# A change to a kernel

A Trainium2 kernel in Tile for eight cores. Each change is traced through the code before it is run; then its result is given, and at the end why.

## The inputs

From the reference program:

~~~python
kernel_name = 'mk_vit_tower_d1_tok_img1024_r4_2f1231'
~~~

The reference program's inputs, by name, type and shape, before any split over the cores:

~~~text
x: bfloat16 [16, 3, 96, 96]
L0_tok_W: bfloat16 [256, 768]
L0_tok_b: bfloat16 [256]
L0_tok_cls_token: bfloat16 [1, 1, 256]
L0_tok_pos_embedding: bfloat16 [1, 37, 256]
L0_attn_Wq: bfloat16 [256, 1024]
L0_attn_Wk: bfloat16 [256, 512]
L0_attn_Wv: bfloat16 [256, 512]
L0_attn_Wo: bfloat16 [1024, 256]
L0_ffn_shared_up: bfloat16 [2, 128, 256]
L0_ffn_shared_down: bfloat16 [2, 256, 128]
L0_ffn_routed_up: bfloat16 [16, 128, 256]
L0_ffn_routed_down: bfloat16 [16, 256, 128]
L0_ffn_router_w: bfloat16 [16, 256]
~~~

## The kernel

This version passes the check below.

~~~python
import numpy as np
import ml_dtypes
from concourse import mybir
BF = mybir.dt.bfloat16
F32 = mybir.dt.float32
AF = mybir.ActivationFunctionType
ALU = mybir.AluOpType
AX = mybir.AxisListType
ET = mybir.EngineType
NB, T, D = 2, 37, 128
NT = NB * T
NH, NKV = 8, 4
E = 256
R8 = ("core_a", "core_b", "hbm")
def input_shard_spec():
    return {
        "x": (R8, None, None, None),
        "L0_ffn_routed_up": (R8, None, None),
        "L0_ffn_routed_down": (R8, None, None),
    }
def _constants():
    c = np.zeros((128, 4 * NT), np.float32)
    inv = 1.0 / 10000.0 ** (np.arange(0, D, 2, dtype=np.float32) / D)
    pos = np.tile(np.arange(T, dtype=np.float32), NB)
    ang = np.outer(np.concatenate([inv, inv]), pos)
    quarter = float(D) ** -0.25
    c[:, 0:NT] = np.cos(ang) * quarter
    sign = np.where(np.arange(D) < D // 2, -1.0, 1.0)[:, None]
    c[:, NT:2 * NT] = np.sin(ang) * sign * quarter
    t = np.arange(NT)
    ok = (t[:, None] // T == t[None, :] // T) & (t[None, :] <= t[:, None])
    c[:NT, 2 * NT:3 * NT] = np.where(ok, 0.0, -1e30)
    s = t % T
    sel = np.zeros((128, NT), np.float32)
    sel[s, t] = 1.0
    sel[T, s == 0] = 1.0
    sel[T + 1, s > 0] = 1.0
    c[:, 3 * NT:] = sel
    return c.astype(ml_dtypes.bfloat16)
def kernel(tc, ins, outs):
    nc = tc.nc
    consts = nc.inline_tensor(_constants(), name="vit_consts")
    x = ins["x"]
    out_rows = outs[0][:, :, :].rearrange("(r b) s f -> (b s) r f", r=8)
    with tc.sbuf_pool(name="w", bufs=1) as wp, tc.sbuf_pool(name="a", bufs=1) as ap, \
            tc.psum_pool(name="hp", bufs=1) as hpool, tc.psum_pool(name="tp", bufs=2) as tpool, \
            tc.psum_pool(name="ps", bufs=4) as pp:
        ident_t = ap.tile([128, 128], BF, name="ident")
        nc.gpsimd.memset(ident_t[:], 1.0)
        nc.gpsimd.affine_select(ident_t[:], ident_t[:], pattern=[[-1, 128]], compare_op=ALU.is_equal, fill=0.0, base=0, channel_multiplier=1)
        ident = ident_t[:]
        Wz = ap.tile([128, 256], BF, name="Wz")
        nc.vector.memset(Wz[:], 0.0)
        R = wp.tile([128, E], BF, name="R")
        nc.vector.memset(R[:], 0.0)
        RW = wp.tile([128, E], BF, name="RW")
        nc.vector.memset(RW[:], 0.0)
        epsb = ap.tile([NT, 1], F32, name="epsb")
        nc.vector.memset(epsb[:], 1e-5)
        ones = ap.tile([NT, 128], BF, name="ones")
        nc.vector.memset(ones[:], 1.0)
        XT = ap.tile([128, 2, 3, NT], BF, name="XT")
        nc.vector.memset(XT[:], 0.0)
        Xr = ap.tile([128, 2, 6, 8, 16], BF, name="Xr")
        nc.vector.memset(Xr[:], 0.0)
        X = wp.tile([36, 1536], BF, name="X")
        nc.sync.dma_start(out=X[:], in_=x[:, :, :, :].rearrange("b c (hp p) w -> (b c hp) (p w)", hp=6))
        W = [wp.tile([128, 2, 256], BF, name=f"W{c}") for c in range(3)]
        Wd = ins["L0_tok_W"][:, :].rearrange("(a p) d -> p a d", p=128)
        for c in range(3):
            (nc.scalar, nc.sync)[c % 2].dma_start(out=W[c][:], in_=Wd[:, :, c * 256:(c + 1) * 256])
        nc.gpsimd.dma_start(out=R[0:T, :], in_=ins["L0_tok_pos_embedding"][0, :, :])
        nc.gpsimd.dma_start(out=R[T:T + 1, :], in_=ins["L0_tok_cls_token"][0, :, :])
        nc.gpsimd.dma_start(out=R[T + 1:T + 2, :], in_=ins["L0_tok_b"][:].rearrange("(o e) -> o e", o=1))
        C = wp.tile([128, 4 * NT], BF, name="C")
        nc.sync.dma_start(out=C[:], in_=consts[:, :])
        Wk = wp.tile([128, 2, 512], BF, name="Wk")
        nc.sync.dma_start(out=Wk[:], in_=ins["L0_attn_Wk"][:, :].rearrange("(a p) d -> p a d", p=128))
        Wq = [wp.tile([128, 2, 512], BF, name=f"Wq{i}") for i in range(2)]
        Wqd = ins["L0_attn_Wq"][:, :].rearrange("(a p) d -> p a d", p=128)
        nc.sync.dma_start(out=Wq[0][:], in_=Wqd[:, :, 0:512])
        oU = wp.tile([128, 2, 256], BF, name="oU")
        nc.sync.dma_start(out=oU[:], in_=ins["L0_ffn_routed_up"][:, :, :].rearrange("r e h -> e r h"))
        nc.sync.dma_start(out=Wq[1][:], in_=Wqd[:, :, 512:1024])
        oD = wp.tile([128, 2, 256], BF, name="oD")
        nc.sync.dma_start(out=oD[:], in_=ins["L0_ffn_routed_down"][:, :, :].rearrange("r (p two) e -> p r (two e)", two=2))
        Wv = wp.tile([128, 2, 512], BF, name="Wv")
        nc.sync.dma_start(out=Wv[:], in_=ins["L0_attn_Wv"][:, :].rearrange("(a p) d -> p a d", p=128))
        nc.gpsimd.dma_start(out=RW[0:16, :], in_=ins["L0_ffn_router_w"][:, :])
        sU = wp.tile([128, 2, 256], BF, name="sU")
        nc.sync.dma_start(out=sU[:], in_=ins["L0_ffn_shared_up"][:, :, :].rearrange("r e h -> e r h"))
        sD = wp.tile([128, 2, 256], BF, name="sD")
        nc.sync.dma_start(out=sD[:], in_=ins["L0_ffn_shared_down"][:, :, :].rearrange("r (p two) e -> p r (two e)", two=2))
        Wo = wp.tile([128, 8, 256], BF, name="Wo")
        nc.sync.dma_start(out=Wo[:], in_=ins["L0_attn_Wo"][:, :].rearrange("(a p) d -> p a d", p=128))
        cs = C[:, 0:2 * NT].rearrange("p (k t) -> p k t", k=2).unsqueeze(2).to_broadcast([128, 2, 3, NT])
        mask = C[0:NT, 2 * NT:3 * NT].unsqueeze(1).to_broadcast([NT, 4, NT])
        sel = C[:, 3 * NT:4 * NT]
        UT = ap.tile([128, 8, 2, 2, 128], BF, name="UT")
        DT = ap.tile([128, 8, 2, 2, 128], BF, name="DT")
        every = ap.tile([NT, 8, E], BF, name="every")
        cc_scope = tc.collective(replica_groups=[list(range(8))], shared_outs=[UT[:], DT[:], every[:]], sems=3)
        cc = cc_scope.__enter__()
        semU, semD, semG = cc.sems
        sched = tc.manual_schedule(engines={ET.PE, ET.DVE, ET.Activation})
        sched.__enter__()
        nc.scalar.preload_act_table_set("natural_log_exp_and_others")
        H = hpool.tile([NT, E], F32, name="H")
        scratch = hpool.tile([128, 256], F32, name="scratch")
        def warm(n, cols=256):
            for _ in range(n):
                nc.tensor.matmul(scratch[:, 0:cols], lhsT=Wz[:, 0:128], rhs=Wz[:, 0:cols], start=True, stop=True)
        warm(10)
        Xv = X[:].rearrange("q (hf p w c) -> q hf p w c", hf=2, p=8, w=6)
        for hf in range(2):
            nc.vector.tensor_copy(Xr[0:36, hf].rearrange("q w p c -> q p w c"), Xv[:, hf])
        WT = ap.tile([128, 6, 256], BF, name="WT")
        def w_transposes(c):
            pw = tpool.tile([128, 2, 256], BF, name="pw", tag="tp")
            for hf in range(2):
                for eh in range(2):
                    nc.tensor.transpose(pw[:, hf, eh * 128:(eh + 1) * 128], W[c][:, eh, hf * 128:(hf + 1) * 128], ident)
            return pw
        pX = pp.tile([128, 2, 3, 2, 6, 6], BF, name="pX", tag="ps")
        def x_transposes(hf):
            for w in range(6):
                nc.tensor.transpose(pX[:, hf, :, :, w, :].rearrange("p c b h -> p b c h"), Xr[:, hf, w].rearrange("q p c -> q (p c)"), ident[:, 0:36])
        def x_evac(hf):
            nc.vector.tensor_copy(
                XT[:, hf].rearrange("p c (b t) -> p (c b) t", b=2)[:, :, 1:T].rearrange("p g (h w) -> p g h w", w=6),
                pX[:, hf].rearrange("p c b w h -> p (c b) h w"))
        def embed(k, first=False, last=False):
            nc.tensor.matmul(H[:], lhsT=XT[:, k % 2, k // 2, :], rhs=WT[:, k, :], start=first, stop=last, skip_group_check=True)
        x_transposes(0)
        pw0 = w_transposes(0)
        nc.scalar.copy(WT[:, 0:2, :], pw0[:])
        x_transposes(1)
        x_evac(0)
        pw1 = w_transposes(1)
        x_evac(1)
        nc.scalar.copy(WT[:, 2:4, :], pw1[:])
        pw2 = w_transposes(2)
        nc.vector.tensor_copy(WT[:, 4:6, :], pw2[:])
        embed(0, first=True)
        embed(1)
        embed(2)
        embed(3)
        nc.tensor.matmul(H[:], lhsT=sel, rhs=R[:], start=False, stop=False, skip_group_check=True)
        embed(4)
        embed(5, last=True)
        def layernorm(n, during_rstd, during_center):
            st = ap.tile([NT, 6], F32, name=f"st{n}")
            nc.vector.bn_stats(st[:], H[:])
            mv = ap.tile([NT, 2], F32, name=f"mv{n}")
            nc.vector.bn_aggr(mv[:], st[:])
            lv = ap.tile([NT, 1], F32, name=f"lv{n}")
            nc.scalar.activation(lv[:], mv[:, 1:2], AF.Ln, bias=epsb[:])
            rs = ap.tile([NT, 1], F32, name=f"rs{n}")
            nc.scalar.activation(rs[:], lv[:], AF.Exp, scale=-0.5)
            hc = ap.tile([NT, E], BF, name=f"hc{n}")
            nc.vector.tensor_scalar_sub(hc[:], H[:], mv[:, 0:1])
            during_rstd()
            dg = ap.tile([NT, NT], BF, name=f"dg{n}")
            nc.vector.tensor_scalar_mul(dg[:], ident[0:NT, 0:NT], rs[:])
            during_center()
            pt = pp.tile([128, 2, NT], F32, name=f"pt{n}", tag="ps")
            for c in range(2):
                nc.tensor.matmul(pt[:, c, :], lhsT=hc[:, c * 128:(c + 1) * 128], rhs=dg[:], start=True, stop=True)
            xT = ap.tile([128, 2, NT], BF, name=f"xT{n}")
            nc.scalar.copy(xT[:], pt[:])
            return xT
        def t_expert(src):
            pw = tpool.tile([128, 2, 2, 128], BF, name="pw", tag="tp")
            for r in range(2):
                for c in range(2):
                    nc.tensor.transpose(pw[:, r, c, :], src[:, r, c * 128:(c + 1) * 128], ident)
            return pw
        def rot(i, src):
            t = ap.tile([128, 2, 4, 2, 64], BF, name=f"rot{i}")
            v = src[:].rearrange("p a (h two d) -> p (a h) two d", two=2, d=64)
            tv = t[:].rearrange("p a h two d -> p (a h) two d")
            for s in range(2):
                nc.vector.tensor_copy(tv[:, :, s, :], v[:, :, 1 - s, :])
            return t[:].rearrange("p a h two d -> p a h (two d)")
        rots = []
        UTm = ap.tile([128, 2, 2, 128], BF, name="UTm")
        DTm = ap.tile([128, 2, 2, 128], BF, name="DTm")
        def ln1_fill():
            rots.append(rot(0, Wk))
        def ln1_fill2():
            rots.append(rot(1, Wq[0]))
            warm(3)
            pwU = t_expert(oU)
            nc.scalar.copy(UTm[:], pwU[:])
            warm(3)
        xT = layernorm(1, ln1_fill, ln1_fill2)
        rk, rq = rots[0], [rots[1], rot(2, Wq[1])]
        cc.remote_dma_broadcast_einops(UT[:].rearrange("p R a b c -> p R (a b c)"), UTm[:].rearrange("p a b c -> p (a b c)"), remote_sem=semU, repeat="R p f -> S p R f")
        ORDER = [(0, 1, 4), (5, 6, 7), (2, 3, 8), (9, 10, 11)]
        def head_w(hh):
            if hh < 4:
                return Wk[:].rearrange("p a (h d) -> p a h d", h=4)[:, :, hh], rk[:, :, hh]
            q, j = divmod(hh - 4, 4)
            return Wq[q][:].rearrange("p a (h d) -> p a h d", h=4)[:, :, j], rq[q][:, :, j]
        def qk(g):
            ps = pp.tile([128, 2, 3, NT], F32, name="pqk", tag="ps")
            for j, hh in enumerate(ORDER[g]):
                for r, wt in enumerate(head_w(hh)):
                    for c in range(2):
                        nc.tensor.matmul(ps[:, r, j, :], lhsT=wt[:, c, :], rhs=xT[:, c, :], start=c == 0, stop=c == 1)
            return ps
        def rope(g, ps):
            ab = ap.tile([128, 2, 3, NT], BF, name=f"ab{g}")
            nc.vector.tensor_tensor(ab[:], ps[:], cs, op=ALU.mult)
            return ab
        def kadd(g, ab):
            K = ap.tile([128, 2, NT], BF, name=f"K{g}")
            nc.gpsimd.tensor_tensor(K[:], ab[:, 0, 0:2], ab[:, 1, 0:2], op=ALU.add)
            return K
        def scores(g, abk, abq, K):
            S = pp.tile([NT, 4, NT], F32, name="S", tag="ps")
            nc.tensor.matmul(S[:], lhsT=ident[0:NT, 0:NT], rhs=mask, start=True, stop=False, skip_group_check=True)
            for j in range(4):
                a = abk[:, :, 2] if j == 0 else abq[:, :, j - 1]
                for r in range(2):
                    nc.tensor.matmul(S[:, j, :], lhsT=a[:, r], rhs=K[:, j // 2, :], start=False, stop=r == 1, skip_group_check=True)
            return S
        def softmax_max(g, S):
            nmx = ap.tile([NT, 4], F32, name=f"nmx{g}")
            nc.vector.tensor_reduce(nmx[:], S[:], axis=AX.X, op=ALU.max, negate=True)
            return nmx
        def softmax_exp(g, S, nmx):
            P = ap.tile([NT, 4, NT], BF, name=f"P{g}")
            for j in range(4):
                nc.scalar.activation(P[:, j], S[:, j], AF.Exp, bias=nmx[:, j:j + 1])
            return P
        def p_transpose(g, P):
            pP = pp.tile([NT, 4, NT], BF, name="pP", tag="ps")
            for j in range(4):
                nc.tensor.transpose(pP[:, j, :], P[:, j, :], ident[0:NT, 0:NT])
            PT = ap.tile([NT, 4, NT], BF, name=f"PT{g}")
            nc.vector.tensor_copy(PT[:], pP[:])
            return PT
        OT = ap.tile([128, NH, NT], BF, name="OT")
        def attend(g, PT):
            pR = pp.tile([128, 4, NT], F32, name="pR", tag="ps")
            nc.tensor.matmul(pR[:], lhsT=ones[:], rhs=PT[:], start=True, stop=True)
            pO = pp.tile([128, 4, NT], F32, name="pO", tag="ps")
            for j in range(2):
                kv = g * 2 + j
                nc.tensor.matmul(pO[:, 2 * j:2 * j + 2, :], lhsT=V[:, kv * 128:(kv + 1) * 128], rhs=PT[:, 2 * j:2 * j + 2, :], start=True, stop=True)
            return pR, pO
        def normalize(g, pR, pO):
            rc = ap.tile([128, 4, NT], F32, name=f"rc{g}")
            nc.vector.reciprocal(rc[:], pR[:])
            nc.vector.tensor_tensor(OT[:, g * 4:g * 4 + 4, :], pO[:], rc[:], op=ALU.mult)
        pA = qk(0)
        abA = rope(0, pA)
        KA = kadd(0, abA)
        pB = qk(1)
        abB = rope(1, pB)
        pwD = t_expert(oD)
        nc.scalar.copy(DTm[:], pwD[:])
        pC = qk(2)
        abC = rope(2, pC)
        KC = kadd(1, abC)
        cc.remote_dma_broadcast_einops(DT[:].rearrange("p R a b c -> p R (a b c)"), DTm[:].rearrange("p a b c -> p (a b c)"), remote_sem=semD, repeat="R p f -> S p R f")
        pv = pp.tile([NT, 512], F32, name="pv", tag="ps")
        for c in range(2):
            nc.tensor.matmul(pv[:], lhsT=xT[:, c, :], rhs=Wv[:, c, :], start=c == 0, stop=c == 1)
        V = ap.tile([NT, 512], BF, name="V")
        nc.scalar.copy(V[:], pv[:])
        S0 = scores(0, abA, abB, KA)
        nm0 = softmax_max(0, S0)
        pD = qk(3)
        abD = rope(3, pD)
        P0 = softmax_exp(0, S0, nm0)
        pwS = t_expert(sU)
        sUT = ap.tile([128, 2, 2, 128], BF, name="sUT")
        S1 = scores(1, abC, abD, KC)
        PT0 = p_transpose(0, P0)
        nm1 = softmax_max(1, S1)
        pR0, pO0 = attend(0, PT0)
        P1 = softmax_exp(1, S1, nm1)
        normalize(0, pR0, pO0)
        nc.scalar.copy(sUT[:], pwS[:])
        warm(2)
        pwS2 = t_expert(sD)
        for h in range(4):
            nc.tensor.matmul(H[:], lhsT=OT[:, h, :], rhs=Wo[:, h, :], start=False, stop=False, skip_group_check=True)
        PT1 = p_transpose(1, P1)
        sDT = ap.tile([128, 2, 2, 128], BF, name="sDT")
        nc.scalar.copy(sDT[:], pwS2[:])
        pr = tpool.tile([128, 2, 16], BF, name="pr", tag="tp")
        for c in range(2):
            nc.tensor.transpose(pr[:, c, :], RW[:, c * 128:(c + 1) * 128], ident[:, 0:16])
        RT = ap.tile([128, 2, 16], BF, name="RT")
        nc.scalar.copy(RT[:], pr[:])
        pR1, pO1 = attend(1, PT1)
        normalize(1, pR1, pO1)
        warm(5)
        for h in range(4, 8):
            nc.tensor.matmul(H[:], lhsT=OT[:, h, :], rhs=Wo[:, h, :], start=False, stop=h == NH - 1, skip_group_check=True)
        x2 = layernorm(2, lambda: None, lambda: warm(14))
        cc.wait_inc(semU, 16, acquire=[UT[:]])
        cc.wait_inc(semD, 16, acquire=[DT[:]])
        pl = pp.tile([NT, 16], F32, name="pl", tag="ps")
        for c in range(2):
            nc.tensor.matmul(pl[:], lhsT=x2[:, c, :], rhs=RT[:, c, :], start=c == 0, stop=c == 1)
        def up_w(e):
            return sUT[:, e - 16] if e >= 16 else UT[:, e // 2, e % 2]
        def down_w(e):
            return sDT[:, e - 16] if e >= 16 else DT[:, e // 2, e % 2]
        pu = []
        def up(g):
            p = pp.tile([128, 6, NT], F32, name="pu", tag="ps")
            for j in range(6):
                for c in range(2):
                    nc.tensor.matmul(p[:, j, :], lhsT=up_w(g * 6 + j)[:, c, :], rhs=x2[:, c, :], start=c == 0, stop=c == 1)
            pu.append(p)
        nm = ap.tile([NT, 1], F32, name="nm")
        nc.vector.tensor_reduce(nm[:], pl[:], axis=AX.X, op=ALU.max, negate=True)
        ex = ap.tile([NT, 16], F32, name="ex")
        nc.scalar.activation(ex[:], pl[:], AF.Exp, bias=nm[:])
        nc.scalar.preload_act_table(AF.Gelu)
        L = ap.tile([NT, 16], F32, name="L")
        nc.vector.tensor_copy(L[:], pl[:])
        m8 = ap.tile([NT, 8], F32, name="m8")
        nc.vector.max(m8[:], L[:])
        up(0)
        up(1)
        se = ap.tile([NT, 1], F32, name="se")
        nc.vector.reduce_sum(se[:], ex[:], axis=AX.X)
        g1 = ap.tile([NT, 16], F32, name="g1")
        nc.vector.scalar_tensor_tensor(g1[:], L[:], m8[:, 3:4], ex[:], op0=ALU.is_ge, op1=ALU.mult)
        rse = ap.tile([NT, 1], F32, name="rse")
        nc.vector.reciprocal(rse[:], se[:])
        gt = ap.tile([NT, 16], BF, name="gt")
        nc.vector.tensor_scalar_mul(gt[:], g1[:], rse[:])
        pg = [tpool.tile([128, 12, NT], BF, name="pga", tag="tp"), tpool.tile([128, 4, NT], BF, name="pgb", tag="tp")]
        def gate_ap(e):
            return pg[0][:, e] if e < 12 else pg[1][:, e - 12]
        for e in range(16):
            nc.tensor.transpose(gate_ap(e), gt[:, e:e + 1].to_broadcast([NT, 128]), ident[0:NT, 0:NT])
        up(2)
        Hp = H[:].rearrange("t (p two) -> t two p", two=2)
        act = [ap.tile([128, 6, NT], BF, name=f"act{g}") for g in range(3)]
        ag = [ap.tile([128, 6, NT], BF, name=f"ag{g}") for g in range(3)]
        def gelu(g, lo=0, hi=6):
            nc.scalar.activation(act[g][:, lo:hi], pu[g][:, lo:hi], AF.Gelu)
        def gate_mul(g):
            n = 4 if g == 2 else 6
            src = pg[1][:] if g == 2 else pg[0][:, g * 6:g * 6 + 6]
            nc.vector.tensor_tensor(ag[g][:, 0:n], src, act[g][:, 0:n], op=ALU.mult)
        def down(e, last=False):
            g, j = divmod(e, 6)
            lhs = act[g] if e >= 16 else ag[g]
            nc.tensor.matmul(Hp, lhsT=lhs[:, j, :], rhs=down_w(e), start=False, stop=last, skip_group_check=True)
        warm(6)
        gelu(0)
        gate_mul(0)
        gelu(1)
        for e in range(6):
            down(e)
        gate_mul(1)
        gelu(2, 0, 4)
        gelu(2, 4, 6)
        gate_mul(2)
        for e in range(6, 12):
            down(e)
        for e in (12, 13, 14, 15, 16):
            down(e)
        down(17, last=True)
        mine = ap.tile([NT, E], BF, name="mine")
        nc.scalar.copy(mine[:, 0:128], H[:, 0:128])
        nc.vector.tensor_copy(mine[:, 128:256], H[:, 128:256])
        sched.__exit__(None, None, None)
        cc.remote_dma_broadcast_einops(every[:], mine[:], remote_sem=semG, repeat="R p f -> S p R f")
        cc.wait_inc(semG, 16, acquire=[every[:]])
        cc_scope.__exit__(None, None, None)
        nc.sync.dma_start(out=out_rows, in_=every[:])
~~~

## The check

Each version is built for the chip and then run in the instruction-level simulator with its race detector on. The run must end, and the outputs must be finite and agree with the reference within bounds. A version can fail by a data race, a semaphore race, a deadlock, NaN or inf, wrong values, a read of memory that it has not written, or a refusal by the build. The simulator fills memory that was never written with NaN and refuses most reads of bytes that still belong to an earlier tile. Tile gives a tile its slot at its first write; tiles of one tag take their slots in the order in which the code first writes them, while other ready work may be reordered; a deadlock over slots is found when the kernel is built.

## Change 1, to the kernel above

~~~diff
--- before.py
+++ after.py
@@ -45,6 +45,7 @@
     with tc.sbuf_pool(name="w", bufs=1) as wp, tc.sbuf_pool(name="a", bufs=1) as ap, \
             tc.psum_pool(name="hp", bufs=1) as hpool, tc.psum_pool(name="tp", bufs=2) as tpool, \
             tc.psum_pool(name="ps", bufs=4) as pp:
+        nc.scalar.preload_act_table_set("natural_log_exp_and_others")
         ident_t = ap.tile([128, 128], BF, name="ident")
         nc.gpsimd.memset(ident_t[:], 1.0)
         nc.gpsimd.affine_select(ident_t[:], ident_t[:], pattern=[[-1, 128]], compare_op=ALU.is_equal, fill=0.0, base=0, channel_multiplier=1)
@@ -53,46 +54,44 @@
         nc.vector.memset(Wz[:], 0.0)
         R = wp.tile([128, E], BF, name="R")
         nc.vector.memset(R[:], 0.0)
+        Xr = ap.tile([128, 2, 6, 8, 16], BF, name="Xr")
+        nc.vector.memset(Xr[:], 0.0)
+        XT = ap.tile([128, 2, 3, NT], BF, name="XT")
+        nc.vector.memset(XT[:], 0.0)
         RW = wp.tile([128, E], BF, name="RW")
-        nc.vector.memset(RW[:], 0.0)
+        nc.gpsimd.memset(RW[:], 0.0)
         epsb = ap.tile([NT, 1], F32, name="epsb")
         nc.vector.memset(epsb[:], 1e-5)
-        ones = ap.tile([NT, 128], BF, name="ones")
-        nc.vector.memset(ones[:], 1.0)
-        XT = ap.tile([128, 2, 3, NT], BF, name="XT")
-        nc.vector.memset(XT[:], 0.0)
-        Xr = ap.tile([128, 2, 6, 8, 16], BF, name="Xr")
-        nc.vector.memset(Xr[:], 0.0)
         X = wp.tile([36, 1536], BF, name="X")
         nc.sync.dma_start(out=X[:], in_=x[:, :, :, :].rearrange("b c (hp p) w -> (b c hp) (p w)", hp=6))
         W = [wp.tile([128, 2, 256], BF, name=f"W{c}") for c in range(3)]
         Wd = ins["L0_tok_W"][:, :].rearrange("(a p) d -> p a d", p=128)
         for c in range(3):
             (nc.scalar, nc.sync)[c % 2].dma_start(out=W[c][:], in_=Wd[:, :, c * 256:(c + 1) * 256])
-        nc.gpsimd.dma_start(out=R[0:T, :], in_=ins["L0_tok_pos_embedding"][0, :, :])
-        nc.gpsimd.dma_start(out=R[T:T + 1, :], in_=ins["L0_tok_cls_token"][0, :, :])
-        nc.gpsimd.dma_start(out=R[T + 1:T + 2, :], in_=ins["L0_tok_b"][:].rearrange("(o e) -> o e", o=1))
         C = wp.tile([128, 4 * NT], BF, name="C")
-        nc.sync.dma_start(out=C[:], in_=consts[:, :])
+        nc.sync.dma_start(out=R[0:T, :], in_=ins["L0_tok_pos_embedding"][0, :, :])
+        nc.scalar.dma_start(out=R[T:T + 1, :], in_=ins["L0_tok_cls_token"][0, :, :])
+        nc.sync.dma_start(out=R[T + 1:T + 2, :], in_=ins["L0_tok_b"][:].rearrange("(o e) -> o e", o=1))
+        nc.scalar.dma_start(out=C[:], in_=consts[:, :])
         Wk = wp.tile([128, 2, 512], BF, name="Wk")
         nc.sync.dma_start(out=Wk[:], in_=ins["L0_attn_Wk"][:, :].rearrange("(a p) d -> p a d", p=128))
+        oU = wp.tile([128, 2, 256], BF, name="oU")
+        nc.sync.dma_start(out=oU[:], in_=ins["L0_ffn_routed_up"][:, :, :].rearrange("r e h -> e r h"))
         Wq = [wp.tile([128, 2, 512], BF, name=f"Wq{i}") for i in range(2)]
         Wqd = ins["L0_attn_Wq"][:, :].rearrange("(a p) d -> p a d", p=128)
         nc.sync.dma_start(out=Wq[0][:], in_=Wqd[:, :, 0:512])
-        oU = wp.tile([128, 2, 256], BF, name="oU")
-        nc.sync.dma_start(out=oU[:], in_=ins["L0_ffn_routed_up"][:, :, :].rearrange("r e h -> e r h"))
         nc.sync.dma_start(out=Wq[1][:], in_=Wqd[:, :, 512:1024])
         oD = wp.tile([128, 2, 256], BF, name="oD")
         nc.sync.dma_start(out=oD[:], in_=ins["L0_ffn_routed_down"][:, :, :].rearrange("r (p two) e -> p r (two e)", two=2))
         Wv = wp.tile([128, 2, 512], BF, name="Wv")
         nc.sync.dma_start(out=Wv[:], in_=ins["L0_attn_Wv"][:, :].rearrange("(a p) d -> p a d", p=128))
-        nc.gpsimd.dma_start(out=RW[0:16, :], in_=ins["L0_ffn_router_w"][:, :])
+        Wo = wp.tile([128, 8, 256], BF, name="Wo")
+        nc.sync.dma_start(out=Wo[:], in_=ins["L0_attn_Wo"][:, :].rearrange("(a p) d -> p a d", p=128))
+        nc.sync.dma_start(out=RW[0:16, :], in_=ins["L0_ffn_router_w"][:, :])
         sU = wp.tile([128, 2, 256], BF, name="sU")
         nc.sync.dma_start(out=sU[:], in_=ins["L0_ffn_shared_up"][:, :, :].rearrange("r e h -> e r h"))
         sD = wp.tile([128, 2, 256], BF, name="sD")
         nc.sync.dma_start(out=sD[:], in_=ins["L0_ffn_shared_down"][:, :, :].rearrange("r (p two) e -> p r (two e)", two=2))
-        Wo = wp.tile([128, 8, 256], BF, name="Wo")
-        nc.sync.dma_start(out=Wo[:], in_=ins["L0_attn_Wo"][:, :].rearrange("(a p) d -> p a d", p=128))
         cs = C[:, 0:2 * NT].rearrange("p (k t) -> p k t", k=2).unsqueeze(2).to_broadcast([128, 2, 3, NT])
         mask = C[0:NT, 2 * NT:3 * NT].unsqueeze(1).to_broadcast([NT, 4, NT])
         sel = C[:, 3 * NT:4 * NT]
@@ -104,7 +103,6 @@
         semU, semD, semG = cc.sems
         sched = tc.manual_schedule(engines={ET.PE, ET.DVE, ET.Activation})
         sched.__enter__()
-        nc.scalar.preload_act_table_set("natural_log_exp_and_others")
         H = hpool.tile([NT, E], F32, name="H")
         scratch = hpool.tile([128, 256], F32, name="scratch")
         def warm(n, cols=256):
@@ -136,13 +134,14 @@
         nc.scalar.copy(WT[:, 0:2, :], pw0[:])
         x_transposes(1)
         x_evac(0)
+        x_evac(1)
         pw1 = w_transposes(1)
-        x_evac(1)
-        nc.scalar.copy(WT[:, 2:4, :], pw1[:])
-        pw2 = w_transposes(2)
-        nc.vector.tensor_copy(WT[:, 4:6, :], pw2[:])
+        nc.vector.tensor_copy(WT[:, 2:4, :], pw1[:])
         embed(0, first=True)
         embed(1)
+        pw2 = w_transposes(2)
+        nc.scalar.copy(WT[:, 4, :], pw2[:, 0])
+        nc.vector.tensor_copy(WT[:, 5, :], pw2[:, 1])
         embed(2)
         embed(3)
         nc.tensor.matmul(H[:], lhsT=sel, rhs=R[:], start=False, stop=False, skip_group_check=True)
@@ -175,26 +174,26 @@
                 for c in range(2):
                     nc.tensor.transpose(pw[:, r, c, :], src[:, r, c * 128:(c + 1) * 128], ident)
             return pw
-        def rot(i, src):
+        def rot(i, src, eng):
             t = ap.tile([128, 2, 4, 2, 64], BF, name=f"rot{i}")
             v = src[:].rearrange("p a (h two d) -> p (a h) two d", two=2, d=64)
             tv = t[:].rearrange("p a h two d -> p (a h) two d")
             for s in range(2):
-                nc.vector.tensor_copy(tv[:, :, s, :], v[:, :, 1 - s, :])
+                eng.tensor_copy(tv[:, :, s, :], v[:, :, 1 - s, :])
             return t[:].rearrange("p a h two d -> p a h (two d)")
         rots = []
         UTm = ap.tile([128, 2, 2, 128], BF, name="UTm")
         DTm = ap.tile([128, 2, 2, 128], BF, name="DTm")
-        def ln1_fill():
-            rots.append(rot(0, Wk))
-        def ln1_fill2():
-            rots.append(rot(1, Wq[0]))
-            warm(3)
-            pwU = t_expert(oU)
+        rk = rot(0, Wk, nc.gpsimd)
+        rq = [None, None]
+        warm(4)
+        pwU = t_expert(oU)
+        def ln1_center():
+            rq[0] = rot(1, Wq[0], nc.vector)
             nc.scalar.copy(UTm[:], pwU[:])
-            warm(3)
-        xT = layernorm(1, ln1_fill, ln1_fill2)
-        rk, rq = rots[0], [rots[1], rot(2, Wq[1])]
+            warm(8)
+        xT = layernorm(1, lambda: None, ln1_center)
+        rq[1] = rot(2, Wq[1], nc.vector)
         cc.remote_dma_broadcast_einops(UT[:].rearrange("p R a b c -> p R (a b c)"), UTm[:].rearrange("p a b c -> p (a b c)"), remote_sem=semU, repeat="R p f -> S p R f")
         ORDER = [(0, 1, 4), (5, 6, 7), (2, 3, 8), (9, 10, 11)]
         def head_w(hh):
@@ -213,6 +212,10 @@
             ab = ap.tile([128, 2, 3, NT], BF, name=f"ab{g}")
             nc.vector.tensor_tensor(ab[:], ps[:], cs, op=ALU.mult)
             return ab
+        def drain(g, ps):
+            raw = ap.tile([128, 2, 3, NT], BF, name=f"raw{g}")
+            nc.scalar.copy(raw[:], ps[:])
+            return raw
         def kadd(g, ab):
             K = ap.tile([128, 2, NT], BF, name=f"K{g}")
             nc.gpsimd.tensor_tensor(K[:], ab[:, 0, 0:2], ab[:, 1, 0:2], op=ALU.add)
@@ -234,26 +237,34 @@
             for j in range(4):
                 nc.scalar.activation(P[:, j], S[:, j], AF.Exp, bias=nmx[:, j:j + 1])
             return P
+        def softmax_inverse(g, P):
+            sm = ap.tile([NT, 4], F32, name=f"sm{g}")
+            for j in range(2):
+                nc.vector.reduce_sum(sm[:, 2 * j:2 * j + 2], P[:, 2 * j:2 * j + 2], axis=AX.X)
+            ri = ap.tile([NT, 4], BF, name=f"ri{g}")
+            with nc.allow_low_precision("softmax weights are rounded to bf16"):
+                nc.vector.reciprocal(ri[:], sm[:])
+            return ri
         def p_transpose(g, P):
             pP = pp.tile([NT, 4, NT], BF, name="pP", tag="ps")
             for j in range(4):
                 nc.tensor.transpose(pP[:, j, :], P[:, j, :], ident[0:NT, 0:NT])
-            PT = ap.tile([NT, 4, NT], BF, name=f"PT{g}")
-            nc.vector.tensor_copy(PT[:], pP[:])
-            return PT
+            return pP
         OT = ap.tile([128, NH, NT], BF, name="OT")
         def attend(g, PT):
-            pR = pp.tile([128, 4, NT], F32, name="pR", tag="ps")
-            nc.tensor.matmul(pR[:], lhsT=ones[:], rhs=PT[:], start=True, stop=True)
             pO = pp.tile([128, 4, NT], F32, name="pO", tag="ps")
             for j in range(2):
                 kv = g * 2 + j
                 nc.tensor.matmul(pO[:, 2 * j:2 * j + 2, :], lhsT=V[:, kv * 128:(kv + 1) * 128], rhs=PT[:, 2 * j:2 * j + 2, :], start=True, stop=True)
-            return pR, pO
-        def normalize(g, pR, pO):
-            rc = ap.tile([128, 4, NT], F32, name=f"rc{g}")
-            nc.vector.reciprocal(rc[:], pR[:])
-            nc.vector.tensor_tensor(OT[:, g * 4:g * 4 + 4, :], pO[:], rc[:], op=ALU.mult)
+            return pO
+        def spread(g, ri):
+            pR = tpool.tile([128, 4, NT], BF, name="pR", tag="tp")
+            for j in range(4):
+                nc.tensor.transpose(pR[:, j, :], ri[:, j:j + 1].to_broadcast([NT, 128]), ident[0:NT, 0:NT])
+            return pR
+        def project(g):
+            for h in range(4 * g, 4 * g + 4):
+                nc.tensor.matmul(H[:], lhsT=OT[:, h, :], rhs=Wo[:, h, :], start=False, stop=h == NH - 1, skip_group_check=True)
         pA = qk(0)
         abA = rope(0, pA)
         KA = kadd(0, abA)
@@ -262,9 +273,12 @@
         pwD = t_expert(oD)
         nc.scalar.copy(DTm[:], pwD[:])
         pC = qk(2)
-        abC = rope(2, pC)
+        rawC = drain(2, pC)
+        abC = rope(2, rawC)
         KC = kadd(1, abC)
         cc.remote_dma_broadcast_einops(DT[:].rearrange("p R a b c -> p R (a b c)"), DTm[:].rearrange("p a b c -> p (a b c)"), remote_sem=semD, repeat="R p f -> S p R f")
+        pD = qk(3)
+        rawD = drain(3, pD)
         pv = pp.tile([NT, 512], F32, name="pv", tag="ps")
         for c in range(2):
             nc.tensor.matmul(pv[:], lhsT=xT[:, c, :], rhs=Wv[:, c, :], start=c == 0, stop=c == 1)
@@ -272,41 +286,53 @@
         nc.scalar.copy(V[:], pv[:])
         S0 = scores(0, abA, abB, KA)
         nm0 = softmax_max(0, S0)
-        pD = qk(3)
-        abD = rope(3, pD)
+        abD = rope(3, rawD)
         P0 = softmax_exp(0, S0, nm0)
+        S1 = scores(1, abC, abD, KC)
+        warm(2)
+        nm1 = softmax_max(1, S1)
+        ri0 = softmax_inverse(0, P0)
+        pP0 = p_transpose(0, P0)
+        PT0 = ap.tile([NT, 4, NT], BF, name="PT0")
+        nc.vector.tensor_copy(PT0[:], pP0[:])
+        pO0 = attend(0, PT0)
+        pR0 = spread(0, ri0)
+        P1 = softmax_exp(1, S1, nm1)
+        Rb0 = ap.tile([128, 4, NT], BF, name="Rb0")
+        nc.vector.tensor_copy(Rb0[:], pR0[:])
+        nc.vector.tensor_tensor(OT[:, 0:4, :], pO0[:], Rb0[:], op=ALU.mult)
+        warm(2)
+        pP1 = p_transpose(1, P1)
+        PT1 = ap.tile([NT, 4, NT], BF, name="PT1")
+        nc.scalar.copy(PT1[:], pP1[:])
+        ri1 = softmax_inverse(1, P1)
+        project(0)
+        pO1 = attend(1, PT1)
+        pR1 = spread(1, ri1)
+        Rb1 = ap.tile([128, 4, NT], BF, name="Rb1")
+        nc.scalar.copy(Rb1[:], pR1[:])
+        nc.vector.tensor_tensor(OT[:, 4:8, :], pO1[:], Rb1[:], op=ALU.mult)
         pwS = t_expert(sU)
         sUT = ap.tile([128, 2, 2, 128], BF, name="sUT")
-        S1 = scores(1, abC, abD, KC)
-        PT0 = p_transpose(0, P0)
-        nm1 = softmax_max(1, S1)
-        pR0, pO0 = attend(0, PT0)
-        P1 = softmax_exp(1, S1, nm1)
-        normalize(0, pR0, pO0)
         nc.scalar.copy(sUT[:], pwS[:])
-        warm(2)
-        pwS2 = t_expert(sD)
-        for h in range(4):
-            nc.tensor.matmul(H[:], lhsT=OT[:, h, :], rhs=Wo[:, h, :], start=False, stop=False, skip_group_check=True)
-        PT1 = p_transpose(1, P1)
+        project(1)
         sDT = ap.tile([128, 2, 2, 128], BF, name="sDT")
-        nc.scalar.copy(sDT[:], pwS2[:])
-        pr = tpool.tile([128, 2, 16], BF, name="pr", tag="tp")
-        for c in range(2):
-            nc.tensor.transpose(pr[:, c, :], RW[:, c * 128:(c + 1) * 128], ident[:, 0:16])
         RT = ap.tile([128, 2, 16], BF, name="RT")
-        nc.scalar.copy(RT[:], pr[:])
-        pR1, pO1 = attend(1, PT1)
-        normalize(1, pR1, pO1)
-        warm(5)
-        for h in range(4, 8):
-            nc.tensor.matmul(H[:], lhsT=OT[:, h, :], rhs=Wo[:, h, :], start=False, stop=h == NH - 1, skip_group_check=True)
-        x2 = layernorm(2, lambda: None, lambda: warm(14))
+        def ln2_center():
+            pwS2 = t_expert(sD)
+            pr = tpool.tile([128, 2, 16], BF, name="pr", tag="tp")
+            for c in range(2):
+                nc.tensor.transpose(pr[:, c, :], RW[:, c * 128:(c + 1) * 128], ident[:, 0:16])
+            nc.scalar.copy(RT[:], pr[:])
+            nc.scalar.copy(sDT[:], pwS2[:])
+            warm(9)
+        x2 = layernorm(2, lambda: None, ln2_center)
         cc.wait_inc(semU, 16, acquire=[UT[:]])
         cc.wait_inc(semD, 16, acquire=[DT[:]])
         pl = pp.tile([NT, 16], F32, name="pl", tag="ps")
         for c in range(2):
             nc.tensor.matmul(pl[:], lhsT=x2[:, c, :], rhs=RT[:, c, :], start=c == 0, stop=c == 1)
+        SLOTS = [(16, 17, 0, 1, 2, 3), (4, 5, 6, 7, 8, 9), (10, 11, 12, 13, 14, 15)]
         def up_w(e):
             return sUT[:, e - 16] if e >= 16 else UT[:, e // 2, e % 2]
         def down_w(e):
@@ -314,63 +340,60 @@
         pu = []
         def up(g):
             p = pp.tile([128, 6, NT], F32, name="pu", tag="ps")
-            for j in range(6):
+            for j, e in enumerate(SLOTS[g]):
                 for c in range(2):
-                    nc.tensor.matmul(p[:, j, :], lhsT=up_w(g * 6 + j)[:, c, :], rhs=x2[:, c, :], start=c == 0, stop=c == 1)
+                    nc.tensor.matmul(p[:, j, :], lhsT=up_w(e)[:, c, :], rhs=x2[:, c, :], start=c == 0, stop=c == 1)
             pu.append(p)
         nm = ap.tile([NT, 1], F32, name="nm")
         nc.vector.tensor_reduce(nm[:], pl[:], axis=AX.X, op=ALU.max, negate=True)
         ex = ap.tile([NT, 16], F32, name="ex")
-        nc.scalar.activation(ex[:], pl[:], AF.Exp, bias=nm[:])
+        se = ap.tile([NT, 1], F32, name="se")
+        nc.scalar.activation(ex[:], pl[:], AF.Exp, bias=nm[:], accum_out=se[:])
         nc.scalar.preload_act_table(AF.Gelu)
-        L = ap.tile([NT, 16], F32, name="L")
-        nc.vector.tensor_copy(L[:], pl[:])
         m8 = ap.tile([NT, 8], F32, name="m8")
-        nc.vector.max(m8[:], L[:])
+        nc.vector.max(m8[:], pl[:])
         up(0)
         up(1)
-        se = ap.tile([NT, 1], F32, name="se")
-        nc.vector.reduce_sum(se[:], ex[:], axis=AX.X)
         g1 = ap.tile([NT, 16], F32, name="g1")
-        nc.vector.scalar_tensor_tensor(g1[:], L[:], m8[:, 3:4], ex[:], op0=ALU.is_ge, op1=ALU.mult)
+        nc.vector.scalar_tensor_tensor(g1[:], pl[:], m8[:, 3:4], ex[:], op0=ALU.is_ge, op1=ALU.mult)
         rse = ap.tile([NT, 1], F32, name="rse")
         nc.vector.reciprocal(rse[:], se[:])
         gt = ap.tile([NT, 16], BF, name="gt")
         nc.vector.tensor_scalar_mul(gt[:], g1[:], rse[:])
-        pg = [tpool.tile([128, 12, NT], BF, name="pga", tag="tp"), tpool.tile([128, 4, NT], BF, name="pgb", tag="tp")]
-        def gate_ap(e):
-            return pg[0][:, e] if e < 12 else pg[1][:, e - 12]
-        for e in range(16):
-            nc.tensor.transpose(gate_ap(e), gt[:, e:e + 1].to_broadcast([NT, 128]), ident[0:NT, 0:NT])
-        up(2)
+        pg = [tpool.tile([128, 10, NT], BF, name="pga", tag="tp"), tpool.tile([128, 6, NT], BF, name="pgb", tag="tp")]
+        def gate(lo, hi):
+            for e in range(lo, hi):
+                dst = pg[0][:, e] if e < 10 else pg[1][:, e - 10]
+                nc.tensor.transpose(dst, gt[:, e:e + 1].to_broadcast([NT, 128]), ident[0:NT, 0:NT])
         Hp = H[:].rearrange("t (p two) -> t two p", two=2)
         act = [ap.tile([128, 6, NT], BF, name=f"act{g}") for g in range(3)]
         ag = [ap.tile([128, 6, NT], BF, name=f"ag{g}") for g in range(3)]
         def gelu(g, lo=0, hi=6):
             nc.scalar.activation(act[g][:, lo:hi], pu[g][:, lo:hi], AF.Gelu)
         def gate_mul(g):
-            n = 4 if g == 2 else 6
-            src = pg[1][:] if g == 2 else pg[0][:, g * 6:g * 6 + 6]
-            nc.vector.tensor_tensor(ag[g][:, 0:n], src, act[g][:, 0:n], op=ALU.mult)
-        def down(e, last=False):
-            g, j = divmod(e, 6)
-            lhs = act[g] if e >= 16 else ag[g]
-            nc.tensor.matmul(Hp, lhsT=lhs[:, j, :], rhs=down_w(e), start=False, stop=last, skip_group_check=True)
-        warm(6)
-        gelu(0)
+            src = (pg[0][:, 0:4], pg[0][:, 4:10], pg[1][:])[g]
+            lo = 2 if g == 0 else 0
+            nc.vector.tensor_tensor(ag[g][:, lo:6], src, act[g][:, lo:6], op=ALU.mult)
+        def down(g, lo=0, hi=6, last=False):
+            for j in range(lo, hi):
+                e = SLOTS[g][j]
+                lhs = act[g] if e >= 16 else ag[g]
+                nc.tensor.matmul(Hp, lhsT=lhs[:, j, :], rhs=down_w(e), start=False, stop=last and j == 5, skip_group_check=True)
+        warm(2)
+        up(2)
+        gate(0, 10)
+        gelu(0, 0, 2)
+        gelu(0, 2, 6)
         gate_mul(0)
         gelu(1)
-        for e in range(6):
-            down(e)
         gate_mul(1)
-        gelu(2, 0, 4)
-        gelu(2, 4, 6)
+        gelu(2)
         gate_mul(2)
-        for e in range(6, 12):
-            down(e)
-        for e in (12, 13, 14, 15, 16):
-            down(e)
-        down(17, last=True)
+        down(0, 0, 2)
+        gate(10, 16)
+        down(0, 2, 6)
+        down(1)
+        down(2, last=True)
         mine = ap.tile([NT, E], BF, name="mine")
         nc.scalar.copy(mine[:, 0:128], H[:, 0:128])
         nc.vector.tensor_copy(mine[:, 128:256], H[:, 128:256])
~~~

### Trace

1. The hunks in order.
- The ACT table preload moves to the head of the pools, and its later copy is removed.
- Prologue: `Xr`/`XT` memsets move earlier, the `RW` memset goes to gpsimd, `ones` is removed, and the loads of `R`, `C`, `RW`, `oU`, `Wo` move between queues or places.
- Embedding: `x_evac(1)` is earlier, `WT[:, 2:4]` is copied by DVE, and `WT[:, 4]`/`WT[:, 5]` are split over ACT and DVE.
- `rot` takes an engine. `rk` is made on gpsimd. `pwU` (tag "tp") is written before layernorm 1.
- New `drain` (PSUM to `raw{g}`), `softmax_inverse`, `spread` (`pR`, now bf16 under "tp") and `project`. `attend` loses its ones matmul.
- The attention order is rewritten. `pwS`, `pwS2` and `pr` come later.
- Router: `accum_out=se[:]`, and `pl` is read directly instead of through `L`.
- Experts: `SLOTS` regroups them. `pga` becomes [128, 10, NT] and `pgb` becomes [128, 6, NT]. `gate(lo, hi)` is called twice, and `gelu`, `gate_mul` and `down` are reordered.

2. Prologue. Does anything still read `ones`? Its only reader was the removed `pR` matmul. `RW` is zeroed by `nc.gpsimd.memset(RW[:], 0.0)` and then rows 0 to 15 arrive by `nc.sync.dma_start(out=RW[0:16, :]`. Both are accesses Tile tracks, so the write-after-write is ordered by a semaphore. The same holds for `R`.

3. Embedding. `WT` index k pairs with `XT[:, k % 2, k // 2, :]`. For k=0, `WT[:, 0:2]` comes from `pw0`. For k=3, `WT[:, 2:4]` comes from `pw1`. For k=5, `nc.vector.tensor_copy(WT[:, 5, :], pw2[:, 1])` supplies hf=1 of c=2. Both `x_evac` calls precede `embed(0)`. ACT and DVE both read the bank of `pw2`; the Trainium skill's PSUM page calls concurrent reads of a bank by two engines a collision, but the Tile notes say same-bank pairs within a tensor are serialized. That closes the embedding.

4. Tag "tp", two slots, by first write: pw0 a, pw1 b, pw2 a, pwU b, pwD a, pR0 b, pR1 a, pwS b, pwS2 a, pr b, pga a, pgb b. The reader that frees each slot is placed as follows. `pwU` waits for the DVE copy of `pw1`. `pR0` waits for the `UTm` copy in `ln1_center`, and `pR1` for the `DTm` copy. `pwS` waits for the `Rb0` copy, `pwS2` for the `Rb1` copy, and `pr` for the `sUT` copy. `pga` waits for the `sDT` copy. `pgb` would wait for `nc.scalar.copy(RT[:], pr[:])`. Up to here each freeing reader is ahead of the claim and depends only on earlier PE work.

5. Tag "ps", four slots: pX 0, pt1 1, pA 2, pB 3, pC 0, pD 1, pv 2, S0 3, S1 0, pP0 1, pO0 2, pP1 3, pO1 0, pt2 1, pl 2, pu 3, pu 0, pu 1. Does `pP0` wait on anything later? It needs slot 1 from `pD`, freed by `rawD`, which ACT runs before `V`. `pP1` needs `S0` freed by the four exponentials of `P0`. `pO1` reads `PT1`, so it follows `P1` in any case. The last `pu` needs the `xT2` copy. No cycle appears.

6. New operands. `nc.vector.tensor_tensor(OT[:, 0:4, :], pO0[:], Rb0[:]` has one PSUM input, which the PSUM page permits. `scalar_tensor_tensor(g1[:], pl[:], m8[:, 3:4], ex[:]` also has one. gpsimd reads only SBUF in `rot(0, Wk, nc.gpsimd)`. The `spread` transposes take [NT, 128] to [128, NT] in bf16; 4 × 74 × 2 = 592 bytes fits a bank. `pga` takes 10 × 74 × 2 = 1480 bytes. The bf16 reciprocal stands inside `allow_low_precision`.

7. Normalisation. `ri0` is [NT, 4], one inverse per query and head. `spread` sends column j to `pR[:, j, :]` along the query axis, matching `pO[:, j, :]`. `sm` is covered by j=0 (columns 0:2) and j=1 (columns 2:4). `project(0)` covers h 0 to 3, and `project(1)` covers 4 to 7 with `stop` at 7. The values agree with the old form up to rounding.

8. Expert indices. `SLOTS[0]` is (16, 17, 0, 1, 2, 3); `gate_mul(0)` uses `lo = 2`, so `ag[0][:, 2:6]` takes `pg[0][:, 0:4]`, experts 0 to 3. `gate_mul(1)` takes `pg[0][:, 4:10]`, experts 4 to 9. `gate_mul(2)` takes `pg[1][:]`, experts 10 to 15, written through `pg[1][:, e - 10]`. The mapping is consistent.

9. Who writes each gate tile before its read? The emitted order is `gate(0, 10)`, `gelu(0, 0, 2)`, `gelu(0, 2, 6)`, `gate_mul(0)`, `gelu(1)`, `gate_mul(1)`, `gelu(2)`, `gate_mul(2)`, `down(0, 0, 2)`, `gate(10, 16)`. For e from 0 to 9, `gate(0, 10)` writes `pg[0]` before `gate_mul(0)` and `gate_mul(1)`. For e=10, the first write of `pg[1]` is in `gate(10, 16)`, and that call comes after `gate_mul(2)`. Can the engines' overlap rescue this, with PE running ahead? Dependencies come from the order in which accesses are traced: at `gate_mul(2)` there is no earlier writer of `pg[1]`, so no read-after-write edge exists. The later transposes instead become writers that must follow a reader.

10. Does any other line write `pg[1]` earlier? The tile is created by `tpool.tile([128, 6, NT], BF, name="pgb", tag="tp")`, which writes nothing and, by the slot rule, holds no slot until its first write. `warm(2)` writes `scratch`, and `up(2)` writes a "ps" tile. No other write to `pgb` exists. So `gate_mul(2)` reads all 6 × 74 elements of an unwritten tile, whose tag's next slot was last `pr`'s. In the old code all sixteen transposes preceded the first `gate_mul`. The suspicion is confirmed on every schedule.

11. Remaining places. `down(0, 0, 2)` uses shared experts from `act[0][:, 0:2]`, already written, with `sDT` copied in `ln2_center`. `down(2, last=True)` would consume the bad `ag[2]`. The `semU`, `semD` and `semG` waits of 16 are untouched.

12. Ranking. The only fault found is the read of `pgb` before its first write. It is certain, since the emission order itself puts the read first. How the builder words a read of a slotless tile is not shown; a slot cycle reported at build is a lesser possibility, because the later write would also have to follow the reader. Wrong values or NaN would only be consequences of the same read. The forecast is a failure as a read of memory not yet written.

Verdict before the run: it reads memory that it has not written, or goes out of bounds (chance of passing: 3 in 100).

### Result

The version read memory that it had not written, or went out of bounds.

~~~text
concourse.bass_interp.WorkerFailure: Worker process crashed during simulation: 2 (exit code 1), 3 (exit code 1), 5 (exit code 1), 6 (exit code 1), 7 (exit code 1), 8 (exit code 1)
Worker 2 raised RuntimeError: Attempt to read data for psum tensor pgb_532 (id: 31) accessed memory that's potentially conflicting with
- pw_462 (line 172, id: 24)
(The other workers' errors are in this exception's `raised`, and on stderr.)
~~~

## Trying a fix

Steps 9 and 10 found this fault. The message's pgb_532 is `pgb`, read by `gate_mul(2)` before `gate(10, 16)` first writes it. The other tile, pw_462, comes from `t_expert`, likely `pwS2`, whose bytes the premature read meets. `gate(10, 16)` must be traced before `gate_mul(2)`.

~~~diff
--- before.py
+++ after.py
@@ -389,7 +389,7 @@
         gate_mul(1)
         gelu(2)
-        gate_mul(2)
         down(0, 0, 2)
         gate(10, 16)
+        gate_mul(2)
         down(0, 2, 6)
         down(1)
~~~

Six transposes now fill all of `pg[1]` before `gate_mul(2)`, so the read waits for them. PE keeps its order, and `down(0, 0, 2)` needs `act[0]`, written by `gelu(0, 0, 2)`, and `sDT`, copied in `ln2_center`. `pgb` claims a slot freed by the `RT` or `sDT` copy, both earlier, so no cycle arises. The risk left is a value error that the crash hid, such as rounding to bf16 moving a router choice. Chance of passing: 89 in 100.

The patched version passed the check.

The pass confirms that the order of `gate(10, 16)` and `gate_mul(2)` was the fault; the patched version was not run on a chip. The patch cures it and keeps the change's order on PE, DVE and ACT, with `down(0, 0, 2)` still ahead of `gate(10, 16)`. That `pw_462` is `pwS2` stays likely, not shown.

## Why change 1 failed

Tile takes dependencies from the order in which the code issues accesses, and a tile has no slot until its first write; the rule comes from that order and the stated slot rule. The kernel before the change was protected because all sixteen transposes preceded every `gate_mul`. The failing version would go wrong on a chip too (not run): the multiply would take old PSUM contents as the gates of experts 10 to 15.

The trace in hindsight. The forecast was right, and by the real cause. Step 9 decided it, by setting the issue order of `gate_mul(2)` against that of `gate(10, 16)`; step 10 confirmed that no other line writes `pgb`.

Step 10 is doubtful in "whose tag's next slot was last `pr`'s": the message names a tile of `t_expert` instead. Step 4 makes the same assumption in "`pgb` would wait for `nc.scalar.copy(RT[:], pr[:])`" and "`pga` waits for the `sDT` copy". Strict alternation was assumed there, while `RT` is copied before `sDT`, so `pr` is likely released first and the two slots exchanged.

The result settles the doubt in step 12: the build accepted the program, and the simulator refused the read. The pass of the patched version bears out the conclusion of steps 4 and 5, that no slot cycle exists.

To carry over. When a block of writes is split into calls and the calls are moved, check for each consumer that the call that writes the bytes it reads is issued earlier, because Tile never makes a read wait for a write issued after it; its only edge between the two holds the write back until the read is done.
